# Residual add and output path of the last step reworked: accumulating DMAs for the first six panels, preloaded x for the two held panels

A Trainium2 kernel in raw Bass, reviewed for correctness before it was run.

## The reference

~~~python
import numpy as np
import jax
import jax.numpy as jnp
def _softmax(x, axis=-1):
    return jax.nn.softmax(x, axis=axis)
def _gelu(x):
    return jax.nn.gelu(x, approximate=True)
def _silu(x):
    return jax.nn.silu(x)
def _sigmoid(x):
    return jax.nn.sigmoid(x)
def _layernorm(x, axis=-1, eps=1e-05):
    m = jnp.mean(x, axis=axis, keepdims=True)
    v = jnp.var(x, axis=axis, keepdims=True)
    return (x - m) / jnp.sqrt(v + eps)
def _scatter_add(tgt, idx, src, axis=0):
    return tgt.at[idx].add(src)
def _segment_sum(src, seg, n):
    return jax.ops.segment_sum(src, seg, n)
kernel_name = 'mk_adj_preln_d1_adj_r2_1dba7e'
def setup_inputs(seed: int=0):
    np.random.seed(seed)
    _w = jnp.asarray
    def _rec_inputs():
        import jax
        import jax.numpy as jnp
        _gk = jax.random.key(seed)
        x = -0.0002928 + 1 * jax.random.normal(jax.random.fold_in(_gk, 1), (4096, 256), jnp.float32)
        _a = jax.random.bernoulli(jax.random.fold_in(_gk, 2), 0.000488281, (4096, 4096))
        _a = jnp.logical_or(_a, jnp.swapaxes(_a, -1, -2))
        _a = jnp.logical_or(_a, jnp.eye(4096, dtype=bool))
        _af = _a.astype(jnp.float32)
        _af = _af * jax.random.uniform(jax.random.fold_in(_gk, 3), (4096, 4096), jnp.float32, 0.05, 1)
        adj = _af
        return (x, adj)
    x, adj = _rec_inputs()
    def _L0_gnn_setup():
        import jax, jax.numpy as jnp
        import numpy as np
        N = 4096
        DIN = 256
        DOUT = 256
        key = jax.random.key(seed)
        k1, k2, k3 = jax.random.split(key, 3)
        x = jax.random.normal(k1, (N, DIN), dtype=jnp.float32)
        adj = jax.random.uniform(k2, (N, N), dtype=jnp.float32)
        W = jax.random.normal(k3, (DIN, DOUT), dtype=jnp.float32) * (1.0 / np.sqrt(DIN))
        b = jnp.zeros((DOUT,), dtype=jnp.float32)
        return {'x': x, 'adj': adj, 'W': W, 'b': b}
    _L0_gnn_all = _L0_gnn_setup()
    _L0_gnn_in = {k: v for k, v in _L0_gnn_all.items() if k in ('W', 'b')}
    del _L0_gnn_all
    return {'x': x, 'adj': adj, 'L0_gnn_W': _L0_gnn_in['W'], 'L0_gnn_b': _L0_gnn_in['b']}
def reference(x, adj, L0_gnn_W, L0_gnn_b):
    import jax
    import jax.numpy as jnp
    def _L0_gnn_ref(x, adj, W, b):
        import jax, jax.numpy as jnp
        import numpy as np
        N = 4096
        DIN = 256
        DOUT = 256
        rowsum = adj.sum(axis=1)
        d_inv_sqrt = jnp.where(rowsum > 0, rowsum ** (-0.5), 0.0)
        normalized_adj = d_inv_sqrt[:, None] * adj * d_inv_sqrt[None, :]
        support = normalized_adj @ x
        out = support @ W + b
        return jax.nn.relu(out)
    h = jnp.maximum(_layernorm(x, axis=-1), 0.0)
    x = x + _L0_gnn_ref(h, adj, L0_gnn_W, L0_gnn_b)
    return x
_drawn_inputs = setup_inputs
def setup_inputs(seed=0):
    import zlib
    import numpy as np
    out = dict(_drawn_inputs(seed))
    spreads = {'L0_gnn_b': (0.0, 0.1)}
    factors = {}
    for name, (base, spread) in spreads.items():
        noise = np.random.default_rng([zlib.crc32(name.encode()), seed]).standard_normal(out[name].shape)
        drawn = base * np.exp(spread * noise) if base else spread * noise
        out[name] = jnp.asarray(drawn.astype(out[name].dtype))
    for name, factor in factors.items():
        out[name] = (out[name] * factor).astype(out[name].dtype)
    return out
~~~

## The kernel before

This version passed the check below.

~~~python
from contextlib import ExitStack
import numpy as np
import concourse.bass as bass
from concourse import mybir
ALU = mybir.AluOpType
ACT = mybir.ActivationFunctionType
F32 = mybir.dt.float32
F32R = mybir.dt.float32r
P = 128
DMA = 16
EPS = 1e-5
TINY = float(np.finfo(np.float32).tiny)
PW = 512
BW = PW // P
SLOT = 4
WIDTHS = [2] * 14 + [4]
NP = 8
NB = 32
STEPS = len(WIDTHS)
LAST = STEPS - 1
FIRST = [sum(WIDTHS[:k]) for k in range(STEPS)]
NARROW = [w == 2 for w in WIDTHS]
RAW = 7
NC = NB // BW
AHEAD = 5
MADE_IN = {5: 5, 6: 8, 7: 11}
LOADING = {k - 4: c for c, k in MADE_IN.items()}
MEASURING = {k - 3: c for c, k in MADE_IN.items()}
SAVING = {k - 2: c for c, k in MADE_IN.items()}
SPREADING = {k - 1: c for c, k in MADE_IN.items()}
SHIFTING = {k: c for c, k in MADE_IN.items()}
PROJECTING = {k + 1: c for c, k in MADE_IN.items()}
EARLY = 4
HELD = 2
QUICK = 6
FIRST_PART = 4
WARM = 16
FILL = 4
def panel_order(k):
    return list(range(HELD, NP)) + list(range(HELD)) if k in (0, LAST) else list(range(NP))
def slot_table():
    table = []
    for k, width in enumerate(WIDTHS):
        n = SLOT // width
        order = panel_order(k)
        for q in range(NP // n):
            table.append((k, q, order[q * n:(q + 1) * n]))
    return table
SLOTS = slot_table()
BASE = [next(g for g, slot in enumerate(SLOTS) if slot[0] == k) for k in range(STEPS)]
def nat_table():
    table, m = [], EARLY
    for g in range(len(SLOTS)):
        end = min(EARLY + min(2 * (g + 1), g + 4) + max(0, g - 20) // 6, 2 * NB)
        table.append(range(m, end))
        m = end
    return table
NATS = nat_table()
def summed_in(j):
    return next((g for g in range(len(SLOTS)) if 2 * j + 1 in NATS[g]), 0)
def scale_slots():
    table = {}
    for g, (k, q, _) in enumerate(SLOTS):
        for m in NATS[g]:
            if m % 2 and m // 2 >= RAW * BW:
                last = BASE[LAST] - 1
                table.setdefault(min(g + 2, last), []).append(m // 2)
    return table
MADE = scale_slots()
def slot_done(g):
    k, q, panels = SLOTS[g]
    return NP * k + (q + 1) * len(panels) if g >= 0 else 0
def pieces(g):
    return sum(2 if NARROW[k] else 1 for k, _, _ in SLOTS[:g + 1]) if g >= 0 else 0
def at_least(eng, sem, value):
    if value > 0:
        eng.wait_ge(sem, value)
def build(nc, x, x_late, x_t, adj, adj_t, w, b, means_dram, d_dram, out):
    N, D = adj.shape[0], w.shape[2]
    FD = D // P
    HALF = N // 2
    LN = 4
    LA = 4
    RING = 3
    ROT = 2
    LX = 4
    adj_rows = adj.rearrange("(p j) (c k) -> j c p k", p=P, k=HALF)
    with ExitStack() as ctx:
        def sb(name, shape, dt=F32):
            return ctx.enter_context(nc.sbuf_tensor(name, shape, dt))
        def ps(name, shape):
            return ctx.enter_context(nc.psum_tensor(name, shape, F32))
        def sem(name):
            return ctx.enter_context(nc.semaphore(name))
        w_sb = sb("w_sb", [P, FD, D])
        b_sb = sb("b_sb", [P, FD])
        minus_b = sb("minus_b", [P, FD])
        w_hi = sb("w_hi", [P, FD, D], F32R)
        w_lo = sb("w_lo", [P, FD, D], F32R)
        mean_row = sb("mean_row", [P, PW])
        ident = sb("ident", [P, P])
        minus_half = sb("minus_half", [P, BW])
        stats = sb("stats", [P, NB, 6])
        mean2 = sb("mean2", [P, BW])
        mean_dif = sb("mean_dif", [P, BW])
        mean_dif2 = sb("mean_dif2", [P, BW])
        m2 = sb("m2", [P, BW])
        m2_eps = sb("m2_eps", [P, BW])
        var = sb("var", [P, BW])
        minus_mean = sb("minus_mean", [P, NB])
        rstd = sb("rstd", [P, NB])
        part = sb("part", [P, NB, 2])
        row_sum = sb("row_sum", [P, NB])
        row_safe = sb("row_safe", [P, NB])
        row_pos = sb("row_pos", [P, NB])
        row_pow = sb("row_pow", [P, NB])
        d = sb("d", [P, NB])
        s = sb("s", [P, NB])
        G = sb("G", [P, NB, 2, D], F32R)
        acc = sb("acc", [P, NP - HELD, FD, PW])
        nat = [sb(f"nat{e}", [P, HALF]) for e in range(LN)]
        at = [sb(f"at{e}", [P, SLOT, PW]) for e in range(LA)]
        hi = [sb(f"hi{e}", [P, SLOT, PW], F32R) for e in range(RING)]
        lo = [sb(f"lo{e}", [P, SLOT, PW], F32R) for e in range(RING)]
        turned = [sb(f"turned{e}", [P, BW * D]) for e in range(2)]
        def hT(c):
            return turned[c % 2][:, :].rearrange("p (f r) -> p f r", r=PW)
        def hT_part(c, a):
            own = G[:, BW * c:BW * (c + 1), :, :].rearrange("p t a f -> p (t a f)")
            return own[:, a * FD * PW:(a + 1) * FD * PW].rearrange("p (f r) -> p f r", r=PW)
        def parts_count(c):
            return c - FIRST_PART + 1
        def hW(c):
            return turned[c % 2][:, :].rearrange("p (t f) -> p t f", f=D)
        def h(c):
            flat = acc[:, c, :, :].rearrange("p f r -> p (f r)") if c < AHEAD else turned[c % 2][:, :]
            return flat.rearrange("p (t f) -> p t f", f=D)
        def d_row(i):
            n = HALF // PW
            return nat[i // n][:, i % n * PW:(i % n + 1) * PW]
        def x_out(pos):
            e = pos % LX
            flat = nat[2][:, e * BW * D:(e + 1) * BW * D] if e < 2 else turned[e - 2][:, :]
            return flat.rearrange("p (f r) -> p f r", r=PW)
        def total(pos):
            return acc[:, pos % (NP - HELD), :, :]
        held = [ps(f"held{e}", [P, FD, PW]) for e in range(HELD)]
        moved = [ps(f"moved{e}", [P, FD, PW]) for e in range(ROT)]
        x_landed = [sem(f"x_landed{e}") for e in range(NC)]
        w_landed = sem("w_landed")
        b_landed = sem("b_landed")
        nat_landed = [sem(f"nat_landed{e}") for e in range(LN)]
        at_landed = [sem(f"at_landed{e}") for e in range(LA)]
        d_saved = sem("d_saved")
        d_row_landed = [sem(f"d_row_landed{e}") for e in range(2)]
        x_out_landed = [sem(f"x_out_landed{e}") for e in range(LX)]
        consts_made = sem("consts_made")
        x_first = sem("x_first")
        stats_made = sem("stats_made")
        mean_ready = sem("mean_ready")
        rstd_ready = sem("rstd_ready")
        h_ready = sem("h_ready")
        half_turned = sem("half_turned")
        half_hT_ready = sem("half_hT_ready")
        h_turned = sem("h_turned")
        hT_ready = sem("hT_ready")
        x_late_landed = sem("x_late_landed")
        mean_saved = sem("mean_saved")
        mean_row_landed = sem("mean_row_landed")
        shifted = sem("shifted")
        w_hi_made = sem("w_hi_made")
        w_parts_ready = sem("w_parts_ready")
        hT_hi_made = sem("hT_hi_made")
        hT_parts_ready = sem("hT_parts_ready")
        hW_done = sem("hW_done")
        hW_ready = sem("hW_ready")
        raw_hi_made = sem("raw_hi_made")
        raw_ready = sem("raw_ready")
        nat_summed = sem("nat_summed")
        last_early_summed = sem("last_early_summed")
        s_ready = sem("s_ready")
        G_hi_made = sem("G_hi_made")
        G_ready = sem("G_ready")
        hi_ready = sem("hi_ready")
        lo_ready = sem("lo_ready")
        panel_done = sem("panel_done")
        half_done = sem("half_done")
        taken = sem("taken")
        minus_b_made = sem("minus_b_made")
        b_added = sem("b_added")
        rectified = sem("rectified")
        scaled = sem("scaled")
        out_ready = sem("out_ready")
        stored = [sem(f"stored{e}") for e in range(LX)]
        pool_step = sem("pool_step")
        uses = {}
        over = [None] * ROT
        def use(key, pair, signal, count):
            uses[key] = (pair, over[pair])
            over[pair] = (signal, count)
        for c in range(AHEAD):
            if c < FIRST_PART:
                use(("turn", c), c % ROT, hT_ready, c + 1)
            else:
                use(("turn", c), c % ROT, hT_parts_ready, parts_count(c))
        gathered = 0
        for k in range(STEPS):
            for pos, i in enumerate(panel_order(k)):
                if pos == 0 and k in PROJECTING:
                    c = PROJECTING[k]
                    signal, count = (raw_ready, c + 1) if c < RAW else (hW_ready, c - RAW + 1)
                    use(("project", c), gathered % ROT, signal, count)
                if i >= HELD:
                    use(("panel", k, i), gathered % ROT, taken, gathered + 1)
                    gathered += 1
        def pair_of(key):
            return moved[uses[key][0]]
        def chunk_product(c):
            return held[c % HELD] if c < AHEAD else pair_of(("project", c))
        def G_count(j):
            return j - RAW * BW + 1
        def wait_summed(eng, m):
            eng.wait_ge(nat_summed, m + 1 if m < EARLY - 1 else m)
            if m >= EARLY - 1:
                eng.wait_ge(last_early_summed, 1)
        block = ctx.enter_context(nc.Block())
        @block.sync
        def _(sp):
            def load_x(c):
                if c >= AHEAD:
                    sp.wait_ge(hW_done, min(c - 1, AHEAD))
                    at_least(sp, hT_parts_ready, parts_count(c - 2))
                sp.dma_start(h(c), x[c]).then_inc(x_landed[c], DMA)
            def save_mean(c):
                sp.wait_ge(mean_ready, 2 * (c + 1))
                sp.dma_start(means_dram[c - AHEAD], minus_mean[:, c * BW:(c + 1) * BW]).then_inc(mean_saved, DMA)
                sp.dma_start(hT(c), x_late[c - AHEAD]).then_inc(x_late_landed, DMA)
            def spread_mean(c):
                n = c - AHEAD
                sp.wait_ge(mean_saved, DMA * (n + 1))
                at_least(sp, shifted, FD * n)
                row = means_dram[n].rearrange("p t -> (p t)").rearrange("(o r) -> o r", o=1)
                sp.dma_start(mean_row[:, :], row.to_broadcast([P, PW])).then_inc(mean_row_landed, DMA)
            def save_d():
                sp.wait_ge(s_ready, NB)
                sp.dma_start(d_dram, d[:, :]).then_inc(d_saved, DMA)
            def spread_d():
                sp.wait_ge(d_saved, DMA)
                row = d_dram.rearrange("p j -> (p j)").rearrange("(o r) -> o r", o=1)
                for e in range(2):
                    half = row[:, e * HALF:(e + 1) * HALF]
                    sp.dma_start(nat[e][:, :], half.to_broadcast([P, HALF])).then_inc(d_row_landed[e], DMA)
            def load_nat(m):
                if m >= LN:
                    wait_summed(sp, m - LN)
                sp.dma_start(nat[m % LN][:, :], adj_rows[m // 2, m % 2]).then_inc(nat_landed[m % LN], DMA)
            def load_slot(g):
                at_least(sp, lo_ready, pieces(g - LA))
                sp.dma_start(at[g % LA][:, :, :], adj_t[g]).then_inc(at_landed[g % LA], DMA)
            half = BW // 2
            sp.dma_start(h(0)[:, 0:half, :], x[0][:, 0:half, :]).then_inc(x_first, DMA)
            sp.dma_start(h(0)[:, half:BW, :], x[0][:, half:BW, :]).then_inc(x_landed[0], DMA)
            sp.dma_start(w_sb[:, :, :], w).then_inc(w_landed, DMA)
            load_x(1)
            for c in range(2, AHEAD):
                load_x(c)
                load_nat(c - 2)
            load_nat(EARLY - 1)
            load_slot(0)
            load_slot(1)
            sp.dma_start(b_sb[:, :], b).then_inc(b_landed, DMA)
            order = panel_order(LAST)
            for g, (k, q, _) in enumerate(SLOTS):
                if k == LAST and q == 1:
                    wait_summed(sp, 2 * NB - 1)
                    sp.wait_ge(G_ready, G_count(NB - 1))
                    for pos in range(LX):
                        sp.dma_start(x_out(pos), x_t[order[pos]]).then_inc(x_out_landed[pos], DMA)
                if g == BASE[LAST]:
                    spread_d()
                if q == 0 and k in LOADING:
                    load_x(LOADING[k])
                if q == 1 and k in SAVING:
                    save_mean(SAVING[k])
                if q == 1 and k in SPREADING:
                    spread_mean(SPREADING[k])
                for m in NATS[g]:
                    load_nat(m)
                if g == 0:
                    load_slot(2)
                if g + 3 < len(SLOTS):
                    load_slot(g + 3)
                if g == BASE[LAST] - 1:
                    save_d()
            for pos in range(NP - 1):
                sp.wait_ge(out_ready, pos + 1)
                sp.dma_start(out[order[pos]], x_out(pos)).then_inc(stored[pos % LX], DMA)
                if pos + LX < NP:
                    sp.wait_ge(stored[pos % LX], DMA * (pos // LX + 1))
                    sp.dma_start(x_out(pos), x_t[order[pos + LX]]).then_inc(x_out_landed[pos % LX], DMA)
            for f in range(FD):
                sp.wait_ge(out_ready, NP + f)
                sp.dma_start(out[order[NP - 1], :, f, :],
                             x_out(NP - 1)[:, f, :]).then_inc(stored[(NP - 1) % LX], DMA)
            for e in range(LX):
                pieces_stored = len(range(e, NP, LX)) + (FD - 1 if e == (NP - 1) % LX else 0)
                sp.wait_ge(stored[e], DMA * pieces_stored)
        @block.scalar
        def _(act):
            def sum_nat(m):
                act.wait_ge(nat_landed[m % LN], DMA * (m // LN + 1))
                nc.scalar.activation(nat[m % LN][:, :], nat[m % LN][:, :], ACT.Copy,
                                     accum_out=part[:, m // 2, m % 2:m % 2 + 1]).then_inc(nat_summed, 1)
            def round_slot(g):
                k = SLOTS[g][0]
                act.wait_ge(at_landed[g % LA], DMA * (g // LA + 1))
                at_least(act, panel_done, slot_done(g - RING))
                if not NARROW[k]:
                    nc.scalar.copy(hi[g % RING][:, :, :], at[g % LA][:, :, :]).then_inc(hi_ready, 1)
                    return
                for c in range(2):
                    j = FIRST[k] + c
                    act.wait_ge(s_ready, j + 1)
                    nc.scalar.activation(hi[g % RING][:, 2 * c:2 * c + 2, :], at[g % LA][:, 2 * c:2 * c + 2, :],
                                         ACT.Copy, scale=s[:, j:j + 1]).then_inc(hi_ready, 1)
            def take_turned(c):
                act.wait_ge(h_turned, c + 1)
                at_least(act, hW_done, c - 1)
                nc.scalar.copy(hT(c), pair_of(("turn", c))[:, :, :]).then_inc(hT_ready, 1)
            def take_first_half():
                act.wait_ge(half_turned, 1)
                columns = slice(0, PW // 2)
                nc.scalar.copy(hT(0)[:, :, columns],
                               pair_of(("turn", 0))[:, :, columns]).then_inc(half_hT_ready, 1)
            def take_second_half():
                act.wait_ge(h_turned, 1)
                columns = slice(PW // 2, PW)
                nc.scalar.copy(hT(0)[:, :, columns], moved[1][:, :, columns]).then_inc(hT_ready, 1)
            def round_w():
                act.wait_ge(w_landed, DMA)
                nc.scalar.copy(w_hi[:, :, :], w_sb[:, :, :]).then_inc(w_hi_made, 1)
            def take_high(c):
                act.wait_ge(h_turned, c + 1)
                nc.scalar.copy(hT_part(c, 0), pair_of(("turn", c))[:, :, :]).then_inc(hT_hi_made, 1)
            def rectify_h(c):
                act.wait_ge(shifted, FD * (c - AHEAD + 1))
                nc.scalar.activation(hT_part(c, 0), hT(c), ACT.Relu).then_inc(hT_hi_made, 1)
            def round_raw(c):
                act.wait_ge(hW_done, c + 1)
                nc.scalar.copy(G[:, BW * c:BW * (c + 1), 0, :],
                               chunk_product(c)[:, :, :].rearrange("p a (t f) -> p (a t) f", f=D)
                               ).then_inc(raw_hi_made, 1)
            def take_product(c):
                act.wait_ge(hW_done, c + 1)
                nc.scalar.copy(hW(c), chunk_product(c)[:, :, :].rearrange("p a (t f) -> p (a t) f", f=D)
                               ).then_inc(hW_ready, 1)
            def rectify(pos):
                act.wait_ge(scaled, pos + 1)
                for f in range(FD):
                    nc.scalar.activation(total(pos)[:, f, :], total(pos)[:, f, :], ACT.Relu,
                                         bias=b_sb[:, f:f + 1]).then_inc(rectified, 1)
            def add_b(pos):
                act.wait_ge(x_out_landed[pos % LX], DMA * (pos // LX + 1))
                for f in range(FD):
                    nc.scalar.activation(x_out(pos)[:, f, :], x_out(pos)[:, f, :], ACT.Identity,
                                         bias=b_sb[:, f:f + 1]).then_inc(b_added, 1)
            take_first_half()
            take_second_half()
            round_w()
            take_turned(1)
            for c in range(AHEAD - 2):
                round_raw(c)
                if c < 2:
                    sum_nat(c)
                if c + 2 < FIRST_PART:
                    take_turned(c + 2)
                else:
                    take_high(c + 2)
                if c >= 2:
                    sum_nat(c)
            round_slot(0)
            round_slot(1)
            round_raw(AHEAD - 2)
            round_raw(AHEAD - 1)
            for g, (k, q, _) in enumerate(SLOTS):
                if g + 2 < len(SLOTS):
                    round_slot(g + 2)
                if q == 0 and k in PROJECTING:
                    if PROJECTING[k] < RAW:
                        round_raw(PROJECTING[k])
                    else:
                        take_product(PROJECTING[k])
                if q == 1 and k in SHIFTING:
                    rectify_h(SHIFTING[k])
                for m in NATS[g]:
                    sum_nat(m)
                if k == LAST:
                    if q == 0:
                        act.wait_ge(b_landed, DMA)
                    elif q - 1 < QUICK:
                        rectify(q - 1)
                    if q >= QUICK:
                        add_b(q)
        @block.gpsimd
        def _(pool):
            step = [0]
            def then(ins):
                step[0] += 1
                ins.then_inc(pool_step, 1)
                pool.wait_ge(pool_step, step[0])
            then(nc.gpsimd.memset(minus_half[:, :], -0.5))
            then(nc.gpsimd.memset(ident[:, :], 0.0))
            nc.gpsimd.affine_select(out=ident[:, :], in_=ident[:, :], compare_op=ALU.not_equal, fill=1.0,
                                    base=0, pattern=[[-1, P]], channel_multiplier=1).then_inc(consts_made, 1)
            def mean_of(c, half):
                n = BW // 2
                tiles = slice(c * BW + half * n, c * BW + (half + 1) * n)
                own = mean2[:, half * n:(half + 1) * n]
                pool.wait_ge(stats_made, tiles.stop)
                then(nc.gpsimd.tensor_tensor(out=own, in0=stats[:, tiles, 1], in1=stats[:, tiles, 4], op=ALU.add))
                nc.gpsimd.tensor_scalar(minus_mean[:, tiles], own, -0.5, None, ALU.mult).then_inc(mean_ready, 1)
                pool.wait_ge(mean_ready, 2 * c + half + 1)
            def means_of(c):
                tiles = slice(c * BW, (c + 1) * BW)
                pool.wait_ge(stats_made, tiles.stop)
                then(nc.gpsimd.tensor_tensor(out=mean2[:, :], in0=stats[:, tiles, 1], in1=stats[:, tiles, 4],
                                             op=ALU.add))
                nc.gpsimd.tensor_scalar(minus_mean[:, tiles], mean2[:, :], -0.5, None,
                                        ALU.mult).then_inc(mean_ready, 2)
                pool.wait_ge(mean_ready, 2 * (c + 1))
            def rstd_of(c):
                tiles = slice(c * BW, (c + 1) * BW)
                then(nc.gpsimd.tensor_tensor(out=mean_dif[:, :], in0=stats[:, tiles, 1], in1=stats[:, tiles, 4],
                                             op=ALU.subtract))
                then(nc.gpsimd.tensor_tensor(out=m2[:, :], in0=stats[:, tiles, 2], in1=stats[:, tiles, 5],
                                             op=ALU.add))
                then(nc.gpsimd.tensor_tensor(out=mean_dif2[:, :], in0=mean_dif[:, :], in1=mean_dif[:, :],
                                             op=ALU.mult))
                then(nc.gpsimd.tensor_scalar(m2_eps[:, :], m2[:, :], 1.0 / D, EPS, ALU.mult, ALU.add))
                then(nc.gpsimd.tensor_scalar(mean_dif2[:, :], mean_dif2[:, :], 0.25, None, ALU.mult))
                then(nc.gpsimd.tensor_tensor(out=var[:, :], in0=mean_dif2[:, :], in1=m2_eps[:, :], op=ALU.add))
                nc.gpsimd.tensor_tensor(out=rstd[:, tiles], in0=var[:, :], in1=minus_half[:, :],
                                        op=ALU.pow).then_inc(rstd_ready, 1)
            def scale_of(j):
                one = slice(j, j + 1)
                wait_summed(pool, 2 * j + 1)
                then(nc.gpsimd.tensor_tensor(out=row_sum[:, one], in0=part[:, j, 0:1], in1=part[:, j, 1:2],
                                             op=ALU.add))
                nc.gpsimd.tensor_scalar(row_pos[:, one], row_sum[:, one], 0.0, None, ALU.is_gt)
                then(nc.gpsimd.tensor_scalar(row_safe[:, one], row_sum[:, one], TINY, None, ALU.max))
                then(nc.gpsimd.tensor_tensor(out=row_pow[:, one], in0=row_safe[:, one], in1=minus_half[:, 0:1],
                                             op=ALU.pow))
                then(nc.gpsimd.tensor_tensor(out=d[:, one], in0=row_pow[:, one], in1=row_pos[:, one], op=ALU.mult))
                pool.wait_ge(rstd_ready, j // BW + 1)
                nc.gpsimd.tensor_tensor(out=s[:, one], in0=d[:, one], in1=rstd[:, one],
                                        op=ALU.mult).then_inc(s_ready, 1)
            for c, half in ((0, 0), (0, 1), (1, 0), (1, 1), (2, 0), (2, 1)):
                mean_of(c, half)
            means_of(3)
            rstd_of(0)
            means_of(4)
            scale_of(0)
            rstd_of(1)
            scale_of(1)
            for j in range(2, NB):
                k = SLOTS[summed_in(j) - 1][0]
                if k in MEASURING and SLOTS[summed_in(j - 1) - 1][0] < k:
                    means_of(MEASURING[k])
                    rstd_of(MEASURING[k])
                scale_of(j)
                if j < AHEAD:
                    rstd_of(j)
            pool.wait_ge(b_landed, DMA)
            nc.gpsimd.tensor_scalar(minus_b[:, :], b_sb[:, :], -1.0, None, ALU.mult).then_inc(minus_b_made, 1)
        @block.vector
        def _(dve):
            def take_stats(c, tiles=range(BW)):
                for t in tiles:
                    if c == 0 and t == 0:
                        dve.wait_ge(x_first, DMA)
                    if t == (BW // 2 if c == 0 else 0):
                        dve.wait_ge(x_landed[c], DMA)
                    nc.vector.bn_stats(stats[:, c * BW + t, :], h(c)[:, t, :]).then_inc(stats_made, 1)
            def centre(c, tiles=range(BW)):
                at_once = BW if c > 2 else BW // 2
                for t in tiles:
                    j = BW * c + t
                    if t % at_once == 0:
                        dve.wait_ge(mean_ready, 2 * (j + at_once) // BW)
                    nc.vector.tensor_scalar(h(c)[:, t, :], h(c)[:, t, :], minus_mean[:, j:j + 1], 0.0,
                                            ALU.add, ALU.max).then_inc(h_ready, 1)
            def sum_last_early():
                m = EARLY - 1
                dve.wait_ge(nat_landed[m % LN], DMA)
                nc.vector.reduce_sum(part[:, m // 2, m % 2:m % 2 + 1], nat[m % LN][:, :],
                                     axis=mybir.AxisListType.X).then_inc(last_early_summed, 1)
            def rest_of_raw(c):
                dve.wait_ge(raw_hi_made, c + 1)
                tiles = slice(BW * c, BW * (c + 1))
                nc.vector.tensor_tensor(out=G[:, tiles, 1, :],
                                        in0=chunk_product(c)[:, :, :].rearrange("p a (t f) -> p (a t) f", f=D),
                                        in1=G[:, tiles, 0, :].bitcast(F32), op=ALU.subtract).then_inc(raw_ready, 1)
            def rest_of_w():
                dve.wait_ge(w_hi_made, 1)
                nc.vector.tensor_tensor(out=w_lo[:, :, :], in0=w_sb[:, :, :], in1=w_hi[:, :, :].bitcast(F32),
                                        op=ALU.subtract).then_inc(w_parts_ready, 1)
            def rest_of_turned(c):
                dve.wait_ge(hT_hi_made, parts_count(c))
                nc.vector.tensor_tensor(out=hT_part(c, 1), in0=pair_of(("turn", c))[:, :, :],
                                        in1=hT_part(c, 0).bitcast(F32), op=ALU.subtract).then_inc(hT_parts_ready, 1)
            def shift(c):
                n = c - AHEAD
                dve.wait_ge(x_late_landed, DMA * (n + 1))
                dve.wait_ge(mean_row_landed, DMA * (n + 1))
                for f in range(FD):
                    own = hT(c)[:, f, :].rearrange("q (t p) -> q t p", p=P)
                    nc.vector.tensor_tensor(out=own, in0=own, in1=mean_row[:, :].rearrange("q (p t) -> q t p", t=BW),
                                            op=ALU.add).then_inc(shifted, 1)
            def rest_of_h(c):
                dve.wait_ge(hT_hi_made, parts_count(c))
                nc.vector.scalar_tensor_tensor(out=hT_part(c, 1), in0=hT(c), scalar=0.0,
                                               in1=hT_part(c, 0).bitcast(F32), op0=ALU.max,
                                               op1=ALU.subtract).then_inc(hT_parts_ready, 1)
            def make_G(j):
                c = j // BW
                own = hW(c)[:, j % BW, :]
                dve.wait_ge(hW_ready, c - RAW + 1)
                dve.wait_ge(s_ready, j + 1)
                nc.vector.tensor_scalar(G[:, j, 0, :], own, s[:, j:j + 1], None, ALU.mult).then_inc(G_hi_made, 1)
                dve.wait_ge(G_hi_made, G_count(j))
                nc.vector.scalar_tensor_tensor(out=G[:, j, 1, :], in0=own, scalar=s[:, j:j + 1],
                                               in1=G[:, j, 0, :].bitcast(F32), op0=ALU.mult,
                                               op1=ALU.subtract).then_inc(G_ready, 1)
            def subtract(g, c=0):
                k = SLOTS[g][0]
                dve.wait_ge(hi_ready, pieces(g - 1) + c + 1)
                at_least(dve, panel_done, slot_done(g - RING))
                if NARROW[k]:
                    j = FIRST[k] + c
                    tiles = slice(2 * c, 2 * c + 2)
                    nc.vector.scalar_tensor_tensor(out=lo[g % RING][:, tiles, :], in0=at[g % LA][:, tiles, :],
                                                   scalar=s[:, j:j + 1], in1=hi[g % RING][:, tiles, :].bitcast(F32),
                                                   op0=ALU.mult, op1=ALU.subtract).then_inc(lo_ready, 1)
                else:
                    nc.vector.tensor_tensor(out=lo[g % RING][:, :, :], in0=at[g % LA][:, :, :],
                                            in1=hi[g % RING][:, :, :].bitcast(F32),
                                            op=ALU.subtract).then_inc(lo_ready, 1)
            def gather(k, pos):
                i = panel_order(k)[pos]
                if i < HELD:
                    return
                dve.wait_ge(panel_done, NP * k + pos + 1)
                own = acc[:, i - HELD, :, :]
                pair = pair_of(("panel", k, i))
                if k == 0:
                    nc.vector.tensor_copy(own, pair[:, :, :]).then_inc(taken, 1)
                else:
                    dve.wait_ge(taken, (NP - HELD) * (k - 1) + i - HELD + 1)
                    nc.vector.tensor_tensor(out=own, in0=pair[:, :, :], in1=own, op=ALU.add).then_inc(taken, 1)
            def scale_rows(pos):
                i = panel_order(LAST)[pos]
                dve.wait_ge(d_row_landed[i * PW // HALF], DMA)
                if i < HELD:
                    dve.wait_ge(out_ready, pos - (NP - HELD) + 1)
                    if pos < NP - 1:
                        dve.wait_ge(panel_done, NP * LAST + pos + 1)
                else:
                    dve.wait_ge(taken, (NP - HELD) * LAST + i - HELD + 1)
                if pos < NP - 1:
                    whole = held[i] if i < HELD else total(pos)
                    row = d_row(i).rearrange("q (o r) -> q o r", o=1).to_broadcast([P, FD, PW])
                    nc.vector.tensor_tensor(out=total(pos), in0=whole[:, :, :], in1=row,
                                            op=ALU.mult).then_inc(scaled, 1)
            def scale_last(f):
                i = panel_order(LAST)[NP - 1]
                dve.wait_ge(half_done, f + 1)
                nc.vector.tensor_tensor(out=total(NP - 1)[:, f, :], in0=held[i][:, f, :], in1=d_row(i),
                                        op=ALU.mult).then_inc(scaled, 1)
            def add_x(pos):
                dve.wait_ge(rectified, FD * (pos + 1))
                dve.wait_ge(x_out_landed[pos % LX], DMA * (pos // LX + 1))
                nc.vector.tensor_tensor(out=x_out(pos), in0=total(pos), in1=x_out(pos),
                                        op=ALU.add).then_inc(out_ready, 1)
            def finish(pos, f):
                if pos == QUICK and f == 0:
                    dve.wait_ge(minus_b_made, 1)
                dve.wait_ge(scaled, pos + 1 + (f if pos == NP - 1 else 0))
                dve.wait_ge(b_added, FD * (pos - QUICK) + f + 1)
                last = nc.vector.scalar_tensor_tensor(out=x_out(pos)[:, f, :], in0=total(pos)[:, f, :],
                                                      scalar=minus_b[:, f:f + 1], in1=x_out(pos)[:, f, :],
                                                      op0=ALU.max, op1=ALU.add)
                if f == FD - 1 or pos == NP - 1:
                    last.then_inc(out_ready, 1)
            first, second = range(BW // 2), range(BW // 2, BW)
            take_stats(0, first)
            centre(0, first)
            take_stats(0, second)
            centre(0, second)
            take_stats(1)
            centre(1)
            take_stats(2)
            centre(2)
            for c in range(3, AHEAD):
                take_stats(c)
                if c == AHEAD - 1:
                    rest_of_w()
                rest_of_raw(c - 3)
                centre(c)
            sum_last_early()
            rest_of_raw(AHEAD - 3)
            rest_of_turned(AHEAD - 1)
            for c in range(2):
                subtract(0, c)
            for c in range(2):
                subtract(1, c)
            for g, (k, q, panels) in enumerate(SLOTS):
                if NARROW[k] and NARROW[SLOTS[g + 2][0]]:
                    for p in range(2):
                        gather(k, 2 * q + p)
                        subtract(g + 2, p)
                elif NARROW[k]:
                    for p in range(2):
                        gather(k, 2 * q + p)
                    subtract(g + 2)
                elif g + 2 < len(SLOTS):
                    subtract(g + 2)
                if g in (0, 1):
                    rest_of_raw(AHEAD - 2 + g)
                if q == 0 and k in PROJECTING and PROJECTING[k] < RAW:
                    rest_of_raw(PROJECTING[k])
                if q == 0 and k in MEASURING:
                    take_stats(MEASURING[k])
                if q == 0 and k in SHIFTING:
                    shift(SHIFTING[k])
                if q == 2 and k in SHIFTING:
                    rest_of_h(SHIFTING[k])
                for j in MADE.get(g, ()):
                    make_G(j)
                if k == LAST:
                    if 1 <= q <= QUICK:
                        add_x(q - 1)
                    gather(k, q)
                    scale_rows(q)
                    for f in range(FD):
                        if q == NP - 1:
                            scale_last(f)
                        if q >= QUICK:
                            finish(q, f)
        @block.tensor
        def _(pe):
            def pair_free(key):
                if uses[key][1] is not None:
                    signal, count = uses[key][1]
                    pe.wait_ge(signal, count)
            def turn(c, tiles=range(BW)):
                key = ("turn", c)
                pair_free(key)
                into = moved[1] if (c, tiles[0]) == (0, BW // 2) else pair_of(key)
                for t in tiles:
                    pe.wait_ge(h_ready, BW * c + t + 1)
                    for f in range(FD):
                        mm = nc.tensor.transpose(into[:, f, t * P:(t + 1) * P],
                                                 h(c)[:, t, f * P:(f + 1) * P], ident[:, :])
                mm.then_inc(h_turned if tiles[-1] == BW - 1 else half_turned, 1)
            def project(c, tiles=range(BW)):
                half = BW // 2
                if tiles[0] == 0:
                    at_least(pe, raw_ready, c - 1)
                for tile in tiles:
                    if c == 0 and tile == 0:
                        pe.wait_ge(half_hT_ready, 1)
                    if tile == (half if c == 0 else 0):
                        pe.wait_ge(hT_ready, c + 1)
                    own = chunk_product(c)[:, tile // half, tile % half * D:(tile % half + 1) * D]
                    for f in range(FD):
                        mm = nc.tensor.matmul(own, hT(c)[:, f, tile * P:(tile + 1) * P], w_sb[:, f, :],
                                              start=(f == 0), stop=(f == FD - 1))
                if tiles[-1] == BW - 1:
                    mm.then_inc(hW_done, 1)
            def project_parts(c):
                if c < AHEAD:
                    at_least(pe, raw_ready, c - 1)
                else:
                    pair_free(("project", c))
                pe.wait_ge(w_parts_ready, 1)
                pe.wait_ge(hT_parts_ready, parts_count(c))
                half = BW // 2
                for tile in range(BW):
                    own = chunk_product(c)[:, tile // half, tile % half * D:(tile % half + 1) * D]
                    rows = slice(tile * P, (tile + 1) * P)
                    for f in range(FD):
                        high, low = hT_part(c, 0)[:, f, rows], hT_part(c, 1)[:, f, rows]
                        nc.tensor.matmul(own, high, w_hi[:, f, :], start=(f == 0), stop=False)
                        nc.tensor.matmul(own, high, w_lo[:, f, :], start=False, stop=False)
                        mm = nc.tensor.matmul(own, low, w_hi[:, f, :], start=False, stop=(f == FD - 1))
                mm.then_inc(hW_done, 1)
            def multiply(k, pos, i, g, p, only=None):
                if only is not None and only > 0:
                    into = pair_of(("panel", k, i))
                elif i < HELD:
                    into = held[i]
                    if k == 0:
                        pe.wait_ge(raw_ready, AHEAD - (AHEAD - 1 - i) % HELD)
                else:
                    into = pair_of(("panel", k, i))
                    pair_free(("panel", k, i))
                n = len(SLOTS[g][2])
                outer = [(c, f) for f in range(FD) for c in range(WIDTHS[k])] if (k, pos) == (LAST, NP - 1) else \
                    [(c, f) for c in range(WIDTHS[k]) for f in range(FD) if only in (None, c)]
                for c, f in outer:
                    j = FIRST[k] + c
                    t = c * n + p
                    if f == 0 and (c == 0 or NARROW[k]):
                        pe.wait_ge(hi_ready, pieces(g - 1) + c + 1)
                        pe.wait_ge(lo_ready, pieces(g - 1) + c + 1)
                    if f == 0 and pos == 0:
                        if j < RAW * BW:
                            pe.wait_ge(raw_ready, j // BW + 1)
                        else:
                            pe.wait_ge(G_ready, G_count(j))
                    begins = c == 0 and (i >= HELD or k == 0)
                    ends = c == WIDTHS[k] - 1 and (i >= HELD or k == LAST)
                    big, small = (G[:, j, a, f * P:(f + 1) * P] for a in range(2))
                    nc.tensor.matmul(into[:, f, :], big, hi[g % RING][:, t, :], start=begins, stop=False)
                    nc.tensor.matmul(into[:, f, :], big, lo[g % RING][:, t, :], start=False, stop=False)
                    mm = nc.tensor.matmul(into[:, f, :], small, hi[g % RING][:, t, :], start=False, stop=ends)
                    if (k, pos) == (LAST, NP - 1) and c == WIDTHS[k] - 1:
                        mm.then_inc(half_done, 1)
                    if (pos, c, f) == (0, 0, FD - 1) and k in PROJECTING:
                        project_parts(PROJECTING[k])
                if (k, pos) != (LAST, NP - 1) and only in (None, WIDTHS[k] - 1):
                    mm.then_inc(panel_done, 1)
            pe.wait_ge(consts_made, 1)
            for _ in range(WARM):
                nc.tensor.transpose(moved[1][:, 0, 0:P], ident[:, :], ident[:, :])
            turn(0, range(BW // 2))
            for _ in range(FILL):
                nc.tensor.transpose(moved[1][:, 0, 0:P], ident[:, :], ident[:, :])
            pe.wait_ge(w_landed, DMA)
            project(0, range(1))
            turn(0, range(BW // 2, BW))
            project(0, range(1, 2))
            pe.wait_ge(hT_ready, 1)
            turn(1)
            project(0, range(2, BW))
            for c, n in ((1, 2), (2, 1), (3, 0)):
                if n:
                    project(c, range(n))
                turn(c + 1)
                project(c, range(n, BW))
            project_parts(4)
            for g, (k, q, panels) in enumerate(SLOTS):
                if g == 0:
                    for c in range(WIDTHS[k]):
                        for p, i in enumerate(panels):
                            multiply(k, p, i, g, p, c)
                    continue
                for p, i in enumerate(panels):
                    pos = q * len(panels) + p
                    multiply(k, pos, i, g, p)
def kernel(**inputs):
    import concourse.bacc as bacc
    from concourse.bass_utils import run_bass_kernel_spmd
    x, adj, w, b = (np.asarray(inputs[name]) for name in ("x", "adj", "L0_gnn_W", "L0_gnn_b"))
    n, dim = x.shape
    blocks = adj.reshape(NP, PW, P, NB)
    slots = [blocks[panels, :, :, FIRST[k]:FIRST[k] + WIDTHS[k]].transpose(2, 3, 0, 1).reshape(P, SLOT, PW)
             for k, _, panels in SLOTS]
    arrays = {
        "in_x": np.ascontiguousarray(x.reshape(P, NP, BW, dim).transpose(1, 0, 2, 3)),
        "in_x_late": np.ascontiguousarray(x.reshape(P, NP, BW, dim // P, P)[:, AHEAD:].transpose(1, 4, 3, 2, 0)
                                          .reshape(NP - AHEAD, P, dim // P, PW)),
        "in_x_t": np.ascontiguousarray(x.reshape(NP, PW, dim // P, P).transpose(0, 3, 2, 1)),
        "in_adj": np.ascontiguousarray(adj),
        "in_adj_t": np.ascontiguousarray(np.stack(slots)),
        "in_w": np.ascontiguousarray(w.reshape(dim // P, P, dim).transpose(1, 0, 2)),
        "in_b": np.ascontiguousarray(b.reshape(dim // P, P).T),
    }
    nc = bacc.Bacc("TRN2", target_bir_lowering=False, num_devices=1, dynamic_dma_scratch_size=1024)
    args = [nc.dram_tensor(name, a.shape, mybir.dt.from_np(a.dtype), kind="ExternalInput").ap()
            for name, a in arrays.items()]
    means_dram = nc.dram_tensor("means_dram", (NP - AHEAD, P, BW), F32).ap()
    d_dram = nc.dram_tensor("d_dram", (P, NB), F32).ap()
    out = nc.dram_tensor("out", arrays["in_x_t"].shape, F32, kind="ExternalOutput").ap()
    build(nc, *args, means_dram, d_dram, out)
    r = run_bass_kernel_spmd(nc, [arrays], core_ids=[0])
    return np.ascontiguousarray(np.asarray(r.results[0]["out"]).transpose(0, 3, 2, 1)).reshape(n, dim)
~~~

## The change

The change takes the residual addition of the first six output panels off the vector engine. Once a panel has been scaled and rectified in `total(pos)`, a GPSIMD-queue DMA with `accum_op=ALU.add` adds `x_t` into it, and sync stores the panel straight from `total(pos)`. Only the two held panels still need x in SBUF, so their buffers are loaded once up front and the reload after each store disappears. The vector engine loses six adds in the tail.

~~~diff
--- before.py
+++ after.py
@@ -188,8 +188,9 @@
         taken = sem("taken")
         minus_b_made = sem("minus_b_made")
         b_added = sem("b_added")
         rectified = sem("rectified")
+        x_added = sem("x_added")
         scaled = sem("scaled")
         out_ready = sem("out_ready")
         stored = [sem(f"stored{e}") for e in range(LX)]
         pool_step = sem("pool_step")
@@ -273,10 +274,10 @@
             for g, (k, q, _) in enumerate(SLOTS):
                 if k == LAST and q == 1:
                     wait_summed(sp, 2 * NB - 1)
                     sp.wait_ge(G_ready, G_count(NB - 1))
-                    for pos in range(LX):
-                        sp.dma_start(x_out(pos), x_t[order[pos]]).then_inc(x_out_landed[pos], DMA)
+                    for pos in range(QUICK, NP):
+                        sp.dma_start(x_out(pos), x_t[order[pos]]).then_inc(x_out_landed[pos % LX], DMA)
                 if g == BASE[LAST]:
                     spread_d()
                 if q == 0 and k in LOADING:
                     load_x(LOADING[k])
@@ -292,15 +293,16 @@
                     load_slot(g + 3)
                 if g == BASE[LAST] - 1:
                     save_d()
             for pos in range(NP - 1):
-                sp.wait_ge(out_ready, pos + 1)
-                sp.dma_start(out[order[pos]], x_out(pos)).then_inc(stored[pos % LX], DMA)
-                if pos + LX < NP:
-                    sp.wait_ge(stored[pos % LX], DMA * (pos // LX + 1))
-                    sp.dma_start(x_out(pos), x_t[order[pos + LX]]).then_inc(x_out_landed[pos % LX], DMA)
+                if pos < QUICK:
+                    sp.wait_ge(x_added, DMA * (pos + 1))
+                    sp.dma_start(out[order[pos]], total(pos)).then_inc(stored[pos % LX], DMA)
+                else:
+                    sp.wait_ge(out_ready, pos - QUICK + 1)
+                    sp.dma_start(out[order[pos]], x_out(pos)).then_inc(stored[pos % LX], DMA)
             for f in range(FD):
-                sp.wait_ge(out_ready, NP + f)
+                sp.wait_ge(out_ready, NP - QUICK + f)
                 sp.dma_start(out[order[NP - 1], :, f, :],
                              x_out(NP - 1)[:, f, :]).then_inc(stored[(NP - 1) % LX], DMA)
             for e in range(LX):
                 pieces_stored = len(range(e, NP, LX)) + (FD - 1 if e == (NP - 1) % LX else 0)
@@ -359,9 +361,9 @@
                 for f in range(FD):
                     nc.scalar.activation(total(pos)[:, f, :], total(pos)[:, f, :], ACT.Relu,
                                          bias=b_sb[:, f:f + 1]).then_inc(rectified, 1)
             def add_b(pos):
-                act.wait_ge(x_out_landed[pos % LX], DMA * (pos // LX + 1))
+                act.wait_ge(x_out_landed[pos % LX], DMA)
                 for f in range(FD):
                     nc.scalar.activation(x_out(pos)[:, f, :], x_out(pos)[:, f, :], ACT.Identity,
                                          bias=b_sb[:, f:f + 1]).then_inc(b_added, 1)
             take_first_half()
@@ -471,8 +473,12 @@
                 if j < AHEAD:
                     rstd_of(j)
             pool.wait_ge(b_landed, DMA)
             nc.gpsimd.tensor_scalar(minus_b[:, :], b_sb[:, :], -1.0, None, ALU.mult).then_inc(minus_b_made, 1)
+            order = panel_order(LAST)
+            for pos in range(QUICK):
+                pool.wait_ge(rectified, FD * (pos + 1))
+                nc.gpsimd.dma_start(total(pos), x_t[order[pos]], accum_op=ALU.add).then_inc(x_added, DMA)
         @block.vector
         def _(dve):
             def take_stats(c, tiles=range(BW)):
                 for t in tiles:
@@ -560,9 +566,9 @@
             def scale_rows(pos):
                 i = panel_order(LAST)[pos]
                 dve.wait_ge(d_row_landed[i * PW // HALF], DMA)
                 if i < HELD:
-                    dve.wait_ge(out_ready, pos - (NP - HELD) + 1)
+                    dve.wait_ge(stored[(pos - (NP - HELD)) % LX], DMA)
                     if pos < NP - 1:
                         dve.wait_ge(panel_done, NP * LAST + pos + 1)
                 else:
                     dve.wait_ge(taken, (NP - HELD) * LAST + i - HELD + 1)
@@ -575,13 +581,8 @@
                 i = panel_order(LAST)[NP - 1]
                 dve.wait_ge(half_done, f + 1)
                 nc.vector.tensor_tensor(out=total(NP - 1)[:, f, :], in0=held[i][:, f, :], in1=d_row(i),
                                         op=ALU.mult).then_inc(scaled, 1)
-            def add_x(pos):
-                dve.wait_ge(rectified, FD * (pos + 1))
-                dve.wait_ge(x_out_landed[pos % LX], DMA * (pos // LX + 1))
-                nc.vector.tensor_tensor(out=x_out(pos), in0=total(pos), in1=x_out(pos),
-                                        op=ALU.add).then_inc(out_ready, 1)
             def finish(pos, f):
                 if pos == QUICK and f == 0:
                     dve.wait_ge(minus_b_made, 1)
                 dve.wait_ge(scaled, pos + 1 + (f if pos == NP - 1 else 0))
@@ -636,10 +637,8 @@
                     rest_of_h(SHIFTING[k])
                 for j in MADE.get(g, ()):
                     make_G(j)
                 if k == LAST:
-                    if 1 <= q <= QUICK:
-                        add_x(q - 1)
                     gather(k, q)
                     scale_rows(q)
                     for f in range(FD):
                         if q == NP - 1:
~~~

## The check

The check is the build for the chip, then a run in the instruction-level simulator with its race detector on. The run must end, and the outputs must be finite and agree with the reference within bounds. The ways it can end:

A. it passes
B. a data race: two accesses to the same memory (SBUF, PSUM or DRAM) that nothing orders, a PSUM bank conflict among them
C. a semaphore race: a wait that different increments can meet, or an increment or clear that is not ordered with a wait and can change what the wait sees
D. deadlock or hang: instructions wait on each other for ever, whether the build finds the cycle, the simulator stops, or the run times out
E. NaN or inf turns up in an output or on the way
F. wrong values: finite, but they differ from the reference by more than the check allows
G. a read of memory that was never written or still holds another tile's data, or an access out of bounds
H. the build refuses the kernel: no space, an operand or instruction that the hardware rules do not allow, or a check of the builder such as low-precision accumulation
I. the chip stops the program with an error

## The review, before the run

`panel_order(LAST)` is [2,3,4,5,6,7,0,1]. So `total(0..5)` is `acc[:, 0..5]`, and positions 6 and 7 reuse `acc[:, 0]` and `acc[:, 1]`.

**x_added (new), the riskiest place.** GPSIMD issues six DMAs, each with `.then_inc(x_added, DMA)`. The only gate written in the Pool loop is `pool.wait_ge(rectified, FD * (pos + 1))`. Nothing makes DMA pos+1 wait for DMA pos to land: ACT's `rectify(pos+1)` depends on `scaled`, and DVE's scaling of positions 0 to 5 depends on neither `x_added` nor `stored`.

Sync waits for 16, 32, up to 96 on this one semaphore. A DMA's 16 comes as separate increments from up to 16 engines, and the Trainium skill (DMA: Bandwidth & Descriptors) says completion is not FIFO within a queue. It asks for one semaphore per in-flight slot.

So `sp.wait_ge(x_added, DMA * (pos + 1))` at 16 can be met by, say, 12 increments of DMA 0 and 4 of DMA 1. Panel 0 would then be stored while part of its x is still missing. The thresholds 16 to 80 are all open to this; only 96 needs every increment. Panel spacing on PE probably keeps the transfers apart in time, but timing is not an ordering.

The old kernel kept to the rule wherever a wait fell below the final total. `x_first` is separate from `x_landed[0]`, `d_row_landed` has two entries, and the nat and at rings have one semaphore per slot. `mean_row_landed` is serialised through `shifted`.

**stored[e].** It has the same weakness. `scale_rows(6)` waits `stored[0] >= 16` before overwriting `acc[:, 0]`, and `scale_rows(7)` waits `stored[1] >= 16`. `stored[0]` is raised by the stores of positions 0 and 4, and `stored[1]` by 1 and 5. The old loop waited for `stored[pos % LX]` before reusing the slot; that wait is gone. Store 4 can be in flight beside store 0, and their increments can mix. The final waits need totals of 32, 32, 32 and 48, which match all the stores.

**Other counts.**
- `rectified`: two per position over positions 0 to 5, all from ACT in order; Pool waits for 2 to 12. Safe.
- `out_ready`: `finish(6,1)` gives 1, `finish(7,0)` 2 and `finish(7,1)` 3. Sync waits for 1, 2 and 3. Safe.
- `x_out_landed[2]` and `[3]`: one DMA each, and `add_b` waits for 16. Safe.
- `b_added` and `scaled`: thresholds are unchanged and still met.

**Buffers.** `x_out(6)` and `x_out(7)` are `turned[0]` and `turned[1]`. They are loaded behind the same `G_ready` wait that formerly covered positions 2 and 3, so the earlier `hT`/`hW` readers are finished. If the ambiguous counts are set aside, the chain for `acc[:, 0]` is complete: rectify, accumulate, store, then scale position 6.

**Deadlock.** DVE stops at q=6 for store 0. That store needs sync past its slot loop. The last `load_slot` needs `lo_ready` for the slot at q=3, whose `subtract` DVE runs at q=1. ACT reaches `rectify(0)` at q=1. There is no cycle.

**Rules and space.** Accumulating DMA belongs on the GPSIMD queue, and source and destination are both fp32 [128, 2, 512]. No SBUF is added. `dynamic_dma_scratch_size=1024` is small for a queue that previously issued no DMA. At 16 bytes a descriptor it holds about 64 per ring if that size is per partition, and a 128-row copy needs about 9 per engine, or somewhat more with the destination read. This is a minor build or hang risk.

**Numerics.** The first six panels compute relu(total + b) + x, as before. The held panels compute max(total, -b) + (x + b), unchanged. No uninitialised read appears: `total(pos)` is fully written before the accumulation.

The place that deserves the least trust is the shared `x_added`, followed by the `stored` waits on DVE. The main way to pass is a detector that treats DMAs of one queue as completing in order.

A 24%, B 9%, C 57%, D 3%, E 0.5%, F 2%, G 0.5%, H 3%, I 1%.

Forecast: C

## The result

The version failed with a semaphore race.

~~~text
SemaphoreRace: SP (I-401) waits for semaphore $160 x_added >= 16, which can be met by Pool (I-1556) (incremented it to 16) and also by Pool (I-1558) (incremented it to 32): on hardware the wait may pass after either.
~~~

## The repair

A later version passed the same check. Against the failing version:

~~~diff
--- before.py
+++ after.py
@@ -189,10 +189,10 @@
         minus_b_made = sem("minus_b_made")
         b_added = sem("b_added")
         rectified = sem("rectified")
-        x_added = sem("x_added")
+        x_added = [sem(f"x_added{pos}") for pos in range(QUICK)]
         scaled = sem("scaled")
         out_ready = sem("out_ready")
-        stored = [sem(f"stored{e}") for e in range(LX)]
+        stored = [sem(f"stored{pos}") for pos in range(NP)]
         pool_step = sem("pool_step")
         uses = {}
         over = [None] * ROT
@@ -295,18 +295,17 @@
                     save_d()
             for pos in range(NP - 1):
                 if pos < QUICK:
-                    sp.wait_ge(x_added, DMA * (pos + 1))
-                    sp.dma_start(out[order[pos]], total(pos)).then_inc(stored[pos % LX], DMA)
+                    sp.wait_ge(x_added[pos], DMA)
+                    sp.dma_start(out[order[pos]], total(pos)).then_inc(stored[pos], DMA)
                 else:
                     sp.wait_ge(out_ready, pos - QUICK + 1)
-                    sp.dma_start(out[order[pos]], x_out(pos)).then_inc(stored[pos % LX], DMA)
+                    sp.dma_start(out[order[pos]], x_out(pos)).then_inc(stored[pos], DMA)
             for f in range(FD):
                 sp.wait_ge(out_ready, NP - QUICK + f)
                 sp.dma_start(out[order[NP - 1], :, f, :],
-                             x_out(NP - 1)[:, f, :]).then_inc(stored[(NP - 1) % LX], DMA)
-            for e in range(LX):
-                pieces_stored = len(range(e, NP, LX)) + (FD - 1 if e == (NP - 1) % LX else 0)
-                sp.wait_ge(stored[e], DMA * pieces_stored)
+                             x_out(NP - 1)[:, f, :]).then_inc(stored[NP - 1], DMA)
+            for pos in range(NP):
+                sp.wait_ge(stored[pos], DMA * (FD if pos == NP - 1 else 1))
         @block.scalar
         def _(act):
             def sum_nat(m):
@@ -477,7 +476,7 @@
             order = panel_order(LAST)
             for pos in range(QUICK):
                 pool.wait_ge(rectified, FD * (pos + 1))
-                nc.gpsimd.dma_start(total(pos), x_t[order[pos]], accum_op=ALU.add).then_inc(x_added, DMA)
+                nc.gpsimd.dma_start(total(pos), x_t[order[pos]], accum_op=ALU.add).then_inc(x_added[pos], DMA)
         @block.vector
         def _(dve):
             def take_stats(c, tiles=range(BW)):
@@ -567,7 +566,7 @@
                 i = panel_order(LAST)[pos]
                 dve.wait_ge(d_row_landed[i * PW // HALF], DMA)
                 if i < HELD:
-                    dve.wait_ge(stored[(pos - (NP - HELD)) % LX], DMA)
+                    dve.wait_ge(stored[pos - (NP - HELD)], DMA)
                     if pos < NP - 1:
                         dve.wait_ge(panel_done, NP * LAST + pos + 1)
                 else:
~~~

## Which parts matter

Each of these was run through the same check:

- only the part of the repair at lines 306 to 309 (from `x_out(NP - 1)[:, f, :]).then_inc(stored[(NP - 1) % LX], DMA)`) of the failing version: was refused by the build ("IndexError: list index out of range /   line 783, in kernel: build(nc, *args, means_dram, d_dram, out) /   line 228, in build: @block.sync")
- only the part of the repair at lines 570 to 570 (from `dve.wait_ge(stored[(pos - (NP - HELD)) % LX], DMA)`) of the failing version: failed with a semaphore race, as before
- the repair without its part at lines 306 to 309 (from `x_out(NP - 1)[:, f, :]).then_inc(stored[(NP - 1) % LX], DMA)`) of the failing version: deadlocked ("DeadlockException: Deadlock detected! / simulate(): machine quiescent with 5 timeline(s) still parked — deadlock: /   core 0 I-420: parked on SemWait { wait: SyncWait { sync_type: semaphore, id: 168, ant_name: Some("stored0"), wait_mode: sem_ge_imm, wait_value: Some(32), wait_reg: None }, receive_overhead_ns: 0 }")
- the repair without its part at lines 570 to 570 (from `dve.wait_ge(stored[(pos - (NP - HELD)) % LX], DMA)`) of the failing version: passed the check

## Why

The fault is in how the new accumulating DMAs are counted. The Pool loop issues six of them, each ending `.then_inc(x_added, DMA)` on one semaphore. Sync waits on partial totals with `sp.wait_ge(x_added, DMA * (pos + 1))`, so 16 stands for "panel 0 has its x", 32 for panels 0 and 1, and so on up to 96.

That reading needs DMA pos to finish before any increment of DMA pos+1 can arrive, and no line orders them so. The only gate written in the Pool loop is `pool.wait_ge(rectified, FD * (pos + 1))`, and no line of it waits on `x_added`. `rectify(1)` on ACT needs `scaled` at 2, and `scale_rows(1)` on DVE needs neither `x_added` nor `stored`. So the second DMA can be issued while the first is in flight and while sync has not yet passed its wait.

The tool reports this at the lowest threshold. The wait for 16 is the `pos` = 0 trip, since 16 × (0 + 1) = 16. One Pool DMA raised the semaphore to 16 in the simulated run and another raised it to 32. The second is unordered with the wait, so its increments may be among the first 16. By the same arithmetic 32, 48, 64 and 80 are ambiguous. Only 96 needs every increment.

The lines of the repair that remove the reported race make `x_added` a list of QUICK semaphores, raise `x_added[pos]`, and wait for `x_added[pos]` at DMA. Each semaphore now has one DMA, so 16 means that all of that DMA has landed. This is a cure and does not merely silence the check.

The repair also splits `stored` into NP semaphores. In the failing version `stored[0]` is raised by stores 0 and 4, and `scale_rows(6)` waits for 16 on it before overwriting `acc[:, 0]`. Store 4 is not ordered after that wait, so by reading the code it has the same shape, as do stores 1 and 5 on `stored[1]`. No run isolates it: splitting `x_added` alone, or `stored` alone, was not run.

The runs of parts settle the rest:

- The line at 570 does nothing. For pos 6 and 7, `(pos - (NP - HELD)) % LX` is already 0 and 1. Alone it left the race, and the repair passes without it.
- Lines 306 to 309 are bookkeeping for the split of `stored`. Alone they index `stored[NP - 1]`, which is entry 7 of a list of four, and the build stops with the IndexError.
- The repair without those lines deadlocks. In code order, the store of position 0 raises `stored[0]` by 16 in the sync loop, and the store of position 4 now raises `stored[4]`. The old final loop then asks `stored[0]` for DMA × 2 = 32. No further increment exists, so the wait parked on `stored0` at 32 never ends. The other four parked timelines are not printed.

Moving the residual add to the DMA, preloading x for positions 6 and 7, and the new `out_ready` counts are kept unchanged in the later version that passed, so none of them had to be undone.

## On a chip

It could do harm on a chip: the wait for 16 may pass with some increments from the second DMA, so panel 0 could be stored with part of its x not yet added. This rests on the Trainium skill (DMA: Bandwidth & Descriptors), which reports stale data measured on trn2 when two DMAs in flight shared a semaphore. Whether this kernel's timing would bring the two DMAs close enough is not run.

## The review in hindsight

The review was right. The deciding step was "Nothing makes DMA pos+1 wait for DMA pos to land", which it closed by following `rectified` back through ACT and DVE instead of relying on the panels being spaced in time. It then gave a concrete mix, "12 increments of DMA 0 and 4 of DMA 1", for the threshold the tool later named.

It also ranked `x_added` above `stored`, and the message names `x_added`. Its finding that `stored` "has the same weakness" follows from the code and the repair splits it too, but no run tests it alone.

Its count of the final totals, 32, 32, 32 and 48, fits the later deadlock. Once each position has its own semaphore, the total of 32 on `stored[0]` can no longer be reached.

## What to carry to other kernels

When several DMAs raise one semaphore, check for each wait below their final total what keeps a later DMA from being issued before the earlier ones have landed. If nothing does, give each DMA in flight its own semaphore. When a change removes a wait that stood between two uses of a semaphore, look again at every partial threshold on it. After splitting a semaphore, recount every wait on the old one: here a leftover total of 32 on `stored[0]` made a partial repair deadlock.
